# A change to a kernel

A Trainium2 kernel in Tile. Each change is traced through the code before it is run; then its result is given, and at the end why.

## The inputs

From the reference program:

~~~python
kernel_name = 'mk_xattn_seq_d1_seqx_r4_088bf2'
_drawn_inputs = setup_inputs
def setup_inputs(seed: int=0):
    np.random.seed(seed)
    _w = jnp.asarray
    def _rec_inputs():
        import jax
        import jax.numpy as jnp
        _rk = jax.random.key(seed)
        x = -0.000719 + 1.001 * jax.random.normal(jax.random.fold_in(_rk, 1), (8, 112, 320), jnp.float32)
        _lenS = 112 - jax.random.randint(jax.random.fold_in(_rk, 7), (8,), 0, max(1, 112 // 4) + 1, jnp.int32)
        _lenS2 = 375 - jax.random.randint(jax.random.fold_in(_rk, 8), (8,), 0, max(1, 375 // 4) + 1, jnp.int32)
        _ctx_2048P = jax.random.normal(jax.random.fold_in(_rk, 11), (8, 16, 512), jnp.float32)
        _ctx_2048c = jax.random.dirichlet(jax.random.fold_in(_rk, 511), 0.3 * jnp.ones((16,), jnp.float32), (8, 375))
        _ctx_2048t = jnp.einsum('bsk,bkd->bsd', _ctx_2048c, _ctx_2048P)
        _ctx_2048t = _ctx_2048t * jax.lax.rsqrt(jnp.mean(jnp.square(_ctx_2048t)) + 1e-12) * 0.953939
        ctx_2048 = 0.00257118 + 0.99863 * (_ctx_2048t + 0.3 * jax.random.normal(jax.random.fold_in(_rk, 611), (8, 375, 512), jnp.float32))
        fside_S_0 = jax.random.uniform(jax.random.fold_in(_rk, 12), (112,), jnp.float32, 0.0, 0.999706)
        return (x, ctx_2048, fside_S_0)
    x, ctx_2048, fside_S_0 = _rec_inputs()
    def _L0_xattn_setup():
        import jax, jax.numpy as jnp
        import numpy as np
        HEADS = 20
        NUM_TOKENS = 4
        IP_SCALE = 1.0
        SEM_SCALE = 0.5
        RESCALE = 1.0
        EPS = 1e-12
        def _l2norm(x, axis=-1):
            n = jnp.sqrt(jnp.sum(x * x, axis=axis, keepdims=True))
            return x / jnp.maximum(n, EPS)
        key = jax.random.key(seed)
        ks = jax.random.split(key, 10)
        B, S, C = (2, 256, 320)
        T, E = (81, 512)
        inp = {'hidden_states': jax.random.normal(ks[0], (B, S, C), jnp.float32), 'encoder_hidden_states': jax.random.normal(ks[1], (B, T, E), jnp.float32), 'spatial_mask': jax.random.uniform(ks[2], (S,), jnp.float32), 'W_q': jax.random.normal(ks[3], (C, C), jnp.float32) * C ** (-0.5), 'W_k': jax.random.normal(ks[4], (E, C), jnp.float32) * E ** (-0.5), 'W_v': jax.random.normal(ks[5], (E, C), jnp.float32) * E ** (-0.5), 'W_k_ip': jax.random.normal(ks[6], (E, C), jnp.float32) * E ** (-0.5), 'W_v_ip': jax.random.normal(ks[7], (E, C), jnp.float32) * E ** (-0.5), 'W_out': jax.random.normal(ks[8], (C, C), jnp.float32) * C ** (-0.5), 'b_out': jnp.zeros((C,), jnp.float32)}
        return inp
    _L0_xattn_all = _L0_xattn_setup()
    _L0_xattn_in = {k: v for k, v in _L0_xattn_all.items() if k in ('W_q', 'W_k', 'W_v', 'W_k_ip', 'W_v_ip', 'W_out', 'b_out')}
    del _L0_xattn_all
    return {'x': x, 'ctx_2048': ctx_2048, 'fside_S_0': fside_S_0, 'L0_xattn_W_q': _L0_xattn_in['W_q'], 'L0_xattn_W_k': _L0_xattn_in['W_k'], 'L0_xattn_W_v': _L0_xattn_in['W_v'], 'L0_xattn_W_k_ip': _L0_xattn_in['W_k_ip'], 'L0_xattn_W_v_ip': _L0_xattn_in['W_v_ip'], 'L0_xattn_W_out': _L0_xattn_in['W_out'], 'L0_xattn_b_out': _L0_xattn_in['b_out']}
def setup_inputs(seed=0):
    import zlib
    import numpy as np
    out = dict(_drawn_inputs(seed))
    spreads = {'L0_xattn_b_out': (0.0, 0.1)}
    factors = {}
    for name, (base, spread) in spreads.items():
        noise = np.random.default_rng([zlib.crc32(name.encode()), seed]).standard_normal(out[name].shape)
        drawn = base * np.exp(spread * noise) if base else spread * noise
        out[name] = jnp.asarray(drawn.astype(out[name].dtype))
    for name, factor in factors.items():
        out[name] = (out[name] * factor).astype(out[name].dtype)
    return out
~~~

## The kernel

This version passes the check below.

~~~python
from contextlib import ExitStack
import concourse.bass as bass
import concourse.tile as tile
from concourse import mybir
from concourse.masks import make_identity
from concourse._compat import with_exitstack
F32 = mybir.dt.float32
AF = mybir.ActivationFunctionType
ALU = mybir.AluOpType
AX = mybir.AxisListType
HEADS = 20
NIP = 4
SEM_SCALE = 0.5
EPS = 1e-12
@with_exitstack
def kernel_body(
    ctx: ExitStack,
    tc: tile.TileContext,
    x: bass.AP,
    ehs: bass.AP,
    smask: bass.AP,
    w_q: bass.AP,
    w_k: bass.AP,
    w_v: bass.AP,
    w_k_ip: bass.AP,
    w_v_ip: bass.AP,
    w_out: bass.AP,
    b_out: bass.AP,
    out: bass.AP,
):
    nc = tc.nc
    P = 128
    B, S, C = x.shape
    T, E = ehs.shape[1:]
    H = HEADS
    D = C // H
    TT = T - NIP
    NT = (T + P - 1) // P
    TP = NT * P
    NE = E // P
    HC = P // D
    NC = (C + P - 1) // P
    CP = NC * P
    FULL = C // P
    REST = C - FULL * P
    RG = 32
    HN = H * NIP
    VW = NIP + 1 + D
    UW = TT + VW
    UV = UW - D
    SCALE = D ** -0.5
    N = B * NIP
    GROUP = 4
    NG = H // GROUP
    BLK = TP // RG
    QN = P // RG
    WC = [UW - c * P for c in range(NT)]
    GCOL = [sum(WC[:c]) for c in range(NT + 1)]
    GW = GCOL[NT]
    UCOL = QN * GW
    assert (H, D, NC, NT, P) == (20, 16, 3, 3, 128) and RG == 2 * D
    groups = [[i * HC + 2 * a + r for a in range(GROUP)] for i in range(2) for r in range(2)]
    groups.append([2 * HC + a for a in range(GROUP)])
    const = ctx.enter_context(tc.tile_pool(name="const", bufs=1))
    io = ctx.enter_context(tc.tile_pool(name="io", bufs=2))
    work = ctx.enter_context(tc.tile_pool(name="work", bufs=2))
    small = ctx.enter_context(tc.tile_pool(name="small", bufs=3))
    dram = ctx.enter_context(tc.tile_pool(name="dram", bufs=2, space=bass.MemoryType.DRAM))
    ps_qd = ctx.enter_context(tc.tile_pool(name="ps_qd", bufs=4, space=bass.MemoryType.PSUM))
    ps_sc = ctx.enter_context(tc.tile_pool(name="ps_sc", bufs=2, space=bass.MemoryType.PSUM))
    ps_mm = ctx.enter_context(tc.tile_pool(name="ps_mm", bufs=2, space=bass.MemoryType.PSUM))
    def bank(name, spare=False):
        if spare:
            return ps_sc.tile([P, 512], F32, tag="sc", name=name)
        return ps_mm.tile([P, 512], F32, tag="mm", name=name)
    engines = {mybir.EngineType.PE, mybir.EngineType.SP, mybir.EngineType.DVE}
    ctx.enter_context(tc.manual_schedule(engines=engines))
    prologue = ctx.enter_context(ExitStack())
    prologue.enter_context(tc.manual_schedule())
    x_sb = const.tile([S, B, C], F32, tag="x_sb", name="x_sb")
    wq_sb = const.tile([P, NC, CP], F32, tag="wq_sb", name="wq_sb")
    wk_sb = const.tile([P, NE, CP], F32, tag="wk_sb", name="wk_sb")
    wv_sb = const.tile([P, NE, C + REST], F32, tag="wv_sb", name="wv_sb")
    wip = work.tile([P, UCOL], F32, tag="u", name="wip")
    wkip_sb = wip[:, : NE * CP].rearrange("p (e f) -> p e f", f=CP)
    wvip_sb = wip[:, NE * CP : NE * (CP + C)].rearrange("p (e f) -> p e f", f=C)
    wo_sb = const.tile([P, NC, C], F32, tag="wo_sb", name="wo_sb")
    ip_sb = const.tile([N, E], F32, tag="ip_sb", name="ip_sb")
    sm_sb = const.tile([S, 1], F32, tag="sm_sb", name="sm_sb")
    bias_sb = const.tile([S, C], F32, tag="bias_sb", name="bias_sb")
    def load_channels(eng, t, w):
        eng.dma_start(t[:, :FULL, :C], w[: FULL * P, :].rearrange("(i p) f -> p i f", p=P))
        eng.dma_start(t[:REST, FULL, :C], w[FULL * P :, :])
    def load_embed(eng, t, w):
        eng.dma_start(t[:, :, :C], w.rearrange("(e p) f -> p e f", p=P))
    def spread(eng, t):
        v = t[:, :, FULL * P :].rearrange("p k (a r d) -> p k a r d", r=2, d=D)
        for a in (3, 2, 1):
            eng.tensor_copy(v[:, :, a, 0, :], v[:, :, a // 2, a % 2, :])
        eng.memset(v[:, :, :, 1, :], 0.0)
    def load_ctx(b):
        ct = io.tile([P, NT, E], F32, tag="ct", name=f"ct_{b}")
        for c in range(NT):
            rows = min(P, T - c * P)
            some = rows - rows % 16
            nc.sync.dma_start(ct[:some, c, :], ehs[b, c * P : c * P + some, :])
            if some < rows:
                nc.sync.dma_start(ct[some:rows, c, :], ehs[b, c * P + some : c * P + rows, :])
        return ct
    loaded = {0: load_ctx(0)}
    nc.scalar.dma_start(ip_sb, ehs[:, TT:, :])
    wv_in = work.tile([P, BLK, P], F32, tag="xgT", name="wv_in")
    wv_in = wv_in.rearrange("p j k -> p (j k)")[:, : NE * C].rearrange("p (e f) -> p e f", f=C)
    load_embed(nc.sync, wv_in, w_v)
    nc.sync.dma_start(x_sb[:, 0, :], x[0])
    load_channels(nc.sync, wq_sb, w_q)
    load_embed(nc.sync, wk_sb, w_k)
    loaded[1] = load_ctx(1)
    ident = const.tile([P, P], F32, tag="ident", name="ident")
    make_identity(nc, ident)
    nc.gpsimd.memset(wq_sb[REST:, FULL, :], 0.0)
    half = const.tile([P, P], F32, tag="half", name="half")
    nc.gpsimd.memset(half, 1.0)
    for q in range(QN):
        nc.gpsimd.memset(half[q * RG : (q + 1) * RG, q * RG : (q + 1) * RG], 0.5)
    hmask = const.tile([P, HC], F32, tag="hmask", name="hmask")
    nc.vector.tensor_reduce(
        hmask, ident.rearrange("p (h d) -> p h d", d=D), AX.X, ALU.add
    )
    nc.vector.tensor_scalar_mul(hmask, hmask, SCALE)
    emask = const.tile([P, 2], F32, tag="emask", name="emask")
    nc.vector.tensor_reduce(
        emask, hmask.rearrange("p (g r) -> p r g", r=2), AX.X, ALU.add
    )
    ug = const.tile([P, GCOL[NT]], F32, tag="ug", name="ug")
    for c in range(NT):
        nc.gpsimd.memset(ug[:, GCOL[c + 1] - D - 1 : GCOL[c + 1] - D], 1.0)
        nc.gpsimd.memset(ug[:, GCOL[c + 1] - D : GCOL[c + 1]], 0.0)
    NX = 2
    x_ring = []
    for i in range(NX):
        xt = const.tile([P, QN, TP], F32, tag=f"xg_{i}", name=f"xg_{i}")
        nc.gpsimd.memset(xt, 0.0)
        x_ring.append(xt)
    attn_ring = []
    for i in range(2):
        attn_ring.append(const.tile([S, CP], F32, tag=f"attn_{i}", name=f"attn_{i}"))
    k3 = const.tile([P, NT, GROUP, 2, D], F32, tag="k3", name="k3")
    def more_constants():
        nc.gpsimd.memset(k3[:, :, :, 1, :], 0.0)
        nc.gpsimd.memset(wo_sb[REST:, FULL, :], 0.0)
        for at in attn_ring:
            nc.gpsimd.memset(at[:, C:], 0.0)
    ipT = const.tile([P, NE, N], F32, tag="ipT", name="ipT")
    ipnT = const.tile([P, NE, N], F32, tag="ipnT", name="ipnT")
    kip = const.tile([P, NC, N], F32, tag="kip", name="kip")
    kipb = const.tile([P, NC, HC, NIP], F32, tag="kipb", name="kipb")
    vipd = dram.tile([N, C], F32, tag="vipd", name="vipd", bufs=1)
    vipx = dram.tile([2, H, NIP, C], F32, tag="vipx", name="vipx", bufs=1)
    def order_values():
        wv_by = wv_sb[:, :, :C].rearrange("p e (a g d) -> p e a g d", g=NG, d=D)
        for i in range(FULL):
            nc.vector.tensor_copy(
                wv_by[:, :, :, 2 * i : 2 * i + 2, :],
                wv_in[:, :, i * P : (i + 1) * P].rearrange("p e (a r d) -> p e a r d", r=2, d=D),
            )
        nc.vector.tensor_copy(
            wv_by[:, :, :, 2 * FULL, :],
            wv_in[:, :, FULL * P :].rearrange("p e (a d) -> p e a d", d=D),
        )
    def normalised_prompts():
        sq = work.tile([N, E], F32, tag="ipn", name="ipsq", bufs=1)
        ss = small.tile([N, 1], F32, tag="ipss", name="ipss", bufs=1)
        nc.vector.tensor_tensor_reduce(
            out=sq, in0=ip_sb, in1=ip_sb, scale=1.0, scalar=0.0, op0=ALU.mult, op1=ALU.add,
            accum_out=ss,
        )
        nc.vector.tensor_scalar_max(ss, ss, EPS * EPS)
        rn = small.tile([N, 1], F32, tag="iprn", name="iprn", bufs=1)
        nc.scalar.activation(rn, ss, AF.Sqrt)
        nc.vector.reciprocal(rn, rn)
        ipn = work.tile([N, E], F32, tag="ipn", name="ipn", bufs=1)
        nc.vector.tensor_scalar(ipn, ip_sb, rn, 0.5, op0=ALU.mult, op1=ALU.mult)
        yield
        for src, dst, n in ((ipn, ipnT, "n"), (ip_sb, ipT, "r")):
            ps = bank(f"ps_ipT{n}")
            for e in range(NE):
                nc.tensor.transpose(
                    ps[:, e * N : (e + 1) * N], src[:, e * P : (e + 1) * P], ident[:N, :N]
                )
            nc.vector.tensor_copy(
                dst, ps[:, : NE * N].rearrange("p (e n) -> p e n", n=N)
            )
        yield
    def prompt_projections():
        spread(nc.gpsimd, wkip_sb)
        for i in range(NC):
            ps = bank(f"ps_kip{i}")
            for e in range(NE):
                nc.tensor.matmul(
                    ps[:, :N],
                    wkip_sb[:, e, i * P : (i + 1) * P],
                    ipT[:, e, :],
                    start=(e == 0),
                    stop=(e == NE - 1),
                )
            nc.scalar.copy(kip[:, i, :], ps[:, :N])
            nc.vector.tensor_tensor(
                kipb[:, i],
                kip[:, i, :NIP].unsqueeze(1).to_broadcast([P, HC, NIP]),
                hmask.unsqueeze(2).to_broadcast([P, HC, NIP]),
                ALU.mult,
            )
            yield
        ps = bank("ps_vip")
        for e in range(NE):
            nc.tensor.matmul(
                ps[:N, :C], ipT[:, e, :], wvip_sb[:, e, :], start=(e == 0), stop=(e == NE - 1)
            )
        vip = work.tile([N, C], F32, tag="vip", name="vip", bufs=1)
        nc.scalar.copy(vip, ps[:N, :C])
        yield
        nc.sync.dma_start(vipd, vip)
        yield
    queries = {}
    pairs = [[0]] + [list(range(b, min(b + 2, B))) for b in range(1, B, 2)]
    def project_queries(bs):
        n = len(bs)
        xT = work.tile([P, NC, 2 * S], F32, tag="xT", name=f"xT_{bs[0]}", bufs=1)
        qm = work.tile([P, NC, 2, 2 * S], F32, tag="qm", name=f"qm_{bs[0]}", bufs=2)
        qT = const.tile([P, NC, S], F32, tag="qT", name="qT") if bs[0] == 0 else None
        for j, b in enumerate(bs):
            queries[b] = (qT, qm, j)
        nc.gpsimd.memset(xT[REST:, FULL, :], 0.0)
        for i in range(NC):
            cn = min(P, C - i * P)
            if bs[0] == 0:
                ps = ps_qd.tile([P, 512], F32, tag="qd", name=f"ps_x_0_{i}")
            else:
                ps = bank(f"ps_x_{bs[0]}_{i}", spare=bs[0] > 1 and i > 0)
            for j, b in enumerate(bs):
                nc.tensor.transpose(
                    ps[:cn, j * S : (j + 1) * S], x_sb[:, b, i * P : i * P + cn], ident[:S, :S]
                )
            nc.scalar.copy(xT[:cn, i, : n * S], ps[:cn, : n * S])
            yield
        for i in range(NC):
            ps = bank(f"ps_q_{bs[0]}_{i}")
            for j in range(NC):
                nc.tensor.matmul(
                    ps[:, : n * S],
                    wq_sb[:, j, i * P : (i + 1) * P],
                    xT[:, j, : n * S],
                    start=(j == 0),
                    stop=(j == NC - 1),
                )
            for r in range(2 if i < FULL else 1):
                nc.vector.tensor_scalar_mul(
                    qm[:, i, r, : n * S], ps[:, : n * S], emask[:, r : r + 1]
                )
            if qT is not None:
                nc.scalar.copy(qT[:, i, :], ps[:, :S])
            yield
    st = {}
    def load_next(b):
        if 2 <= b < B:
            loaded[b] = load_ctx(b)
    def begin(b):
        s = st[b] = dict(ct=loaded.pop(b))
        s["ctxT"] = work.tile([P, NE, TP], F32, tag="ctxT", name=f"ctxT_{b}")
        nc.gpsimd.memset(s["ctxT"][:, :, T:], 0.0)
        s["kT"] = work.tile([P, NC, T], F32, tag="kT", name=f"kT_{b}")
        s["vext"] = work.tile([P, NT, C + REST], F32, tag="vext", name=f"vext_{b}", bufs=1)
        s["k3"] = k3
        s["vd"] = dram.tile([TP, C], F32, tag="vd", name=f"vd_{b}")
        s["u"] = work.tile([P, UCOL], F32, tag="u", name=f"u_{b}")
        s["vr"] = work.tile([P, BLK, NG, D], F32, tag="vr", name=f"vr_{b}")
        s["ipl"] = work.tile([S, H, NIP], F32, tag="ipl", name=f"ipl_{b}")
        s["ss"] = work.tile([S, H], F32, tag="ss", name=f"ss_{b}")
        s["pvs"] = work.tile([S, H, VW], F32, tag="pvs", name=f"pvs_{b}")
        s["vip"] = work.tile([S, NIP, H, D], F32, tag="vipb", name=f"vip_{b}")
    def region(b, c):
        u = st[b]["u"].rearrange("p (q w) -> p q w", w=GW)
        return u[:, :, GCOL[c] : GCOL[c + 1]]
    def transposed_context(b):
        begin(b)
        s = st[b]
        ct, ctxT = s["ct"], s["ctxT"]
        for c in range(NT):
            rows = min(P, TT - c * P)
            ps = bank(f"ps_c_{b}_{c}", spare=b > 1 and c > 0)
            for e in range(NE):
                nc.tensor.transpose(
                    ps[:, e * P : e * P + rows],
                    ct[:rows, c, e * P : (e + 1) * P],
                    ident[:rows, :rows],
                )
            o = ctxT[:, :, c * P : c * P + rows]
            i = ps.rearrange("p (e t) -> p e t", t=P)[:, :, :rows]
            if c % 2 and b < 1:
                nc.vector.tensor_copy(o, i)
            else:
                nc.scalar.copy(o, i)
            yield
    def awake(n, end=False):
        ps = bank(f"ps_w_{n}", spare=not end)
        for _ in range(n):
            nc.tensor.matmul(ps[:, :P], ident, ident, start=True, stop=True)
    def first_gram():
        ctxT = st[0]["ctxT"]
        banks = []
        for c in range(NT):
            banks.append(ps_qd.tile([P, 512], F32, tag="qd", name=f"ps_g_0_{c}"))
            if c == NT - 1:
                nc.gpsimd.tensor_copy(ctxT[:, :, TT:T], ipnT[:, :, :NIP])
            c0, c1 = c * P, min(c * P + P, T)
            for r in range(c + 1):
                for e in range(NE):
                    nc.tensor.matmul(
                        banks[r][:, c0 - r * P : c1 - r * P],
                        ctxT[:, e, r * P : (r + 1) * P],
                        ctxT[:, e, c0:c1],
                        start=(e == 0),
                        stop=(e == NE - 1),
                    )
                if c == NT - 1:
                    doubled(banks[r], r)
                yield
    def doubled(ps, c):
        t0 = c * P
        k = min(P, TT - t0)
        g = ug[:, GCOL[c] : GCOL[c] + T - t0]
        nc.scalar.mul(g, ps[:, : T - t0], 2.0)
        nc.gpsimd.tensor_tensor(g[:, :k], g[:, :k], half[:, :k], ALU.mult)
    def gram(b):
        ctxT = st[b]["ctxT"]
        nc.gpsimd.tensor_copy(ctxT[:, :, TT:T], ipnT[:, :, b * NIP : (b + 1) * NIP])
        for c in range(NT):
            t0 = c * P
            ps = bank(f"ps_g_{b}_{c}")
            for e in range(NE):
                nc.tensor.matmul(
                    ps[:, : T - t0],
                    ctxT[:, e, t0 : t0 + P],
                    ctxT[:, e, t0:T],
                    start=(e == 0),
                    stop=(e == NE - 1),
                )
            doubled(ps, c)
            yield
    def gram_to_groups(b, blocks):
        for q in blocks:
            for a in range(GROUP):
                nc.sync.dma_start(
                    st[b]["u"][a * RG : (a + 1) * RG, q * GW : (q + 1) * GW],
                    ug[q * RG : (q + 1) * RG, :],
                )
    def keys(b):
        s = st[b]
        if b > 0:
            nc.gpsimd.tensor_copy(s["kT"][:, :, TT:], kip[:, :, b * NIP : (b + 1) * NIP])
        for i in range(NC):
            ps = bank(f"ps_k_{b}_{i}")
            if 0 < b < B - 1 and i == FULL:
                for c in range(NT):
                    rows = min(P, TT - c * P)
                    nc.tensor.transpose(
                        ps[:, c * P : c * P + rows],
                        s["k3"][:rows, c].rearrange("p a r d -> p (a r d)"),
                        ident[:rows, :rows],
                    )
                nc.scalar.copy(s["kT"][:, i, :TT], ps[:, :TT])
                yield
                return
            for e in range(NE):
                nc.tensor.matmul(
                    ps[:, :TT],
                    wk_sb[:, e, i * P : (i + 1) * P],
                    s["ctxT"][:, e, :TT],
                    start=(e == 0),
                    stop=(e == NE - 1),
                )
            nc.scalar.copy(s["kT"][:, i, :TT], ps[:, :TT])
            yield
    def last_keys(b, ps):
        s = st[b]
        for e in range(NE):
            if e == NE // 2:
                yield
            nc.tensor.matmul(
                ps[:, :TT],
                wk_sb[:, e, FULL * P :],
                s["ctxT"][:, e, :TT],
                start=(e == 0),
                stop=(e == NE - 1),
            )
        nc.scalar.copy(s["kT"][:, FULL, :TT], ps[:, :TT])
        yield
    def values(b):
        s = st[b]
        ctxT, vext = s["ctxT"], s["vext"]
        w = C + REST if 0 < b < B - 1 else C
        for c in range(NT):
            ps = bank(f"ps_v_{b}_{c}")
            for e in range(NE):
                nc.tensor.matmul(
                    ps[:, :w],
                    ctxT[:, e, c * P : (c + 1) * P],
                    wv_sb[:, e, :w],
                    start=(e == 0),
                    stop=(e == NE - 1),
                )
            nc.scalar.copy(vext[:, c, :w], ps[:, :w])
            if w > C and c == NT - 1:
                nc.gpsimd.tensor_copy(
                    s["k3"][:, :, :, 0, :],
                    vext[:, :, C:].rearrange("p c (a d) -> p c a d", d=D),
                )
            yield
    def values_to_dram(b, eng, c0=0, c1=NT):
        eng.dma_start(
            st[b]["vd"][c0 * P : c1 * P].rearrange("(c p) x -> p c x", p=P),
            st[b]["vext"][:, c0:c1, :C],
        )
    def values_to_groups(b):
        s = st[b]
        w = NG * D
        for a in range(GROUP):
            nc.sync.dma_start(
                s["vr"][a * RG : (a + 1) * RG].rearrange("p j g d -> p j (g d)"),
                s["vd"][:, a * w : (a + 1) * w].rearrange("(j i) x -> i j x", i=RG),
            )
    def prompt_values(b):
        nc.sync.dma_start(
            st[b]["vip"].rearrange("p n h d -> p (n h d)"),
            vipd[b * NIP : (b + 1) * NIP, :].rearrange("n c -> (n c)").partition_broadcast(S),
        )
    def prompt_values_by_head():
        nc.sync.dma_start(
            vipx,
            vipd[N - 2 * NIP :, :]
            .rearrange("(b n) c -> b n c", n=NIP)
            .unsqueeze(1)
            .to_broadcast([2, H, NIP, C]),
        )
    def load_prompt_values_by_head():
        t = io.tile([P, NT, E], F32, tag="ct", name="bd")
        st[B - 1]["xb"] = t[:S, 2, :C]
        bd = t[:HN, :2, :CP]
        nc.sync.dma_start(bd[:, :, :C], vipx.rearrange("b h n c -> (h n) b c"))
        return bd
    def own_channels(bd):
        nc.gpsimd.memset(bd[:, :, C:], 0.0)
        v = bd[:, :, :C].rearrange("p b (h d) -> p b h d", d=D)
        for sign, base in ((1, 0), (-1, NIP - 1)):
            nc.gpsimd.affine_select(
                out=v,
                in_=v,
                compare_op=ALU.is_ge,
                fill=0.0,
                base=base,
                pattern=[[0, 2], [-sign * NIP, H], [0, D]],
                channel_multiplier=sign,
            )
    def placed(b, g):
        s = st[b]
        for c in range(NT):
            nc.gpsimd.tensor_copy(
                region(b, c)[:, :, UV - c * P :], s["vr"][:, c * QN : (c + 1) * QN, g, :]
            )
    def prompt_logits(b):
        s = st[b]
        qT = queries[b][0]
        ps = bank(f"ps_ip_{b}")
        for i in range(NC):
            heads = slice(0, HC, 1) if i < FULL else slice(0, HC, 2)
            hn = min(HC, H - i * HC)
            nc.tensor.matmul(
                ps[:S, i * HC * NIP : (i * HC + hn) * NIP],
                qT[:, i, :],
                kipb[:, i, heads, :],
                start=True,
                stop=True,
            )
        nc.scalar.copy(s["ipl"], ps[:S, :HN].rearrange("p (h n) -> p h n", n=NIP))
        yield
    def scores(b, g, a, early=False, ps=None):
        s = st[b]
        _, qm, j = queries[b]
        i, r = g // 2, g % 2
        if early and (g + a // 2) % 2:
            ps = ps_qd.tile([P, 512], F32, tag="qd", name=f"ps_s_{b}_{g}_{a}")
        elif ps is None:
            ps = ps_sc.tile([P, 512], F32, tag="sc", name=f"ps_s_{b}_{g}_{a}")
        w = T if b > 0 else TT
        nc.tensor.matmul(
            ps[:S, :w],
            qm[a * RG : (a + 1) * RG, i, r, j * S : (j + 1) * S],
            s["kT"][a * RG : (a + 1) * RG, i, :w],
            start=True,
            stop=True,
        )
        s["sc", g, a] = ps
    def probabilities(b, g, a):
        s = st[b]
        ps = s.pop(("sc", g, a))
        nmx = small.tile([S, 1], F32, tag="nmx", name=f"nmx_{b}_{g}_{a}", bufs=4)
        nc.vector.tensor_reduce(nmx, ps[:S, :TT], AX.X, ALU.max, negate=True)
        if ("p", g) not in s:
            s["p", g] = work.tile([S, GROUP, TT], F32, tag="p", name=f"p_{b}_{g}", bufs=3)
        p = s["p", g][:, a, :]
        nc.scalar.activation(p, ps[:S, :TT], AF.Exp, bias=nmx)
        if b > 0:
            nc.scalar.copy(s["ipl"][:, groups[g][a], :], ps[:S, TT:T])
        xg = x_ring[(b * NG + g) % NX]
        nc.sync.dma_start(
            xg[a * RG : a * RG + S // QN, :, :TT], p
        )
    def transposed(b, g):
        xg = x_ring[(b * NG + g) % NX]
        xT = work.tile([P, BLK, P], F32, tag="xgT", name=f"xgT_{b}_{g}")
        nc.vector.transpose(
            xT.rearrange("p j (k q) -> p q j k", q=QN),
            xg.rearrange("p q (j k) -> p q j k", k=RG),
        )
        st[b]["xT", g] = xT
    def multiplied(b, g):
        s = st[b]
        xT = s.pop(("xT", g))
        banks = []
        for a in range(GROUP):
            if b == B - 1 and g % 2 and g < NG - 1:
                banks.append(bank(f"ps_qd_{b}_{g}_{a}", spare=a > 1))
            else:
                banks.append(ps_qd.tile([P, 512], F32, tag="qd", name=f"ps_qd_{b}_{g}_{a}"))
        for j in range(BLK):
            c, q = j // QN, j % QN
            for a in range(GROUP):
                nc.tensor.matmul(
                    banks[a][:S, j * RG : UW],
                    xT[a * RG : (a + 1) * RG, j, :S],
                    region(b, c)[a * RG : (a + 1) * RG, q, q * RG :],
                    start=(j == 0),
                    stop=(j == BLK - 1),
                )
            yield
        s["qd", g] = banks
    def value_sums(b, g, a0=0):
        s = st[b]
        for h, ps in list(zip(groups[g], s["qd", g]))[a0:]:
            nc.scalar.copy(s["pvs"][:, h, :], ps[:S, TT:UW])
    def shared(b, g, n):
        s = st[b]
        some = list(enumerate(zip(groups[g], s["qd", g])))[:n]
        if b == B - 1:
            t = work.tile([P, NE, TP], F32, tag="ctxT", name=f"shared_{b}_{g}")
            prods = [t[:S, a, :TT] for a, _ in some]
        else:
            t = work.tile([S, NIP, H, D], F32, tag="wv", name=f"shared_{b}_{g}", bufs=1)
            t = t.rearrange("p n h d -> p (n h d)")
            prods = [t[:, a * TP : a * TP + TT] for a, _ in some]
        p = s["p", g]
        for a, (h, ps) in some:
            if b == B - 1:
                nc.scalar.copy(s["pvs"][:, h, :], ps[:S, TT:UW])
            nc.scalar.copy(prods[a], ps[:S, :TT])
        yield
        for a, _ in some:
            nc.gpsimd.tensor_tensor(prods[a], prods[a], p[:, a, :], ALU.mult)
        yield
        for a, (h, _) in some:
            nc.scalar.activation(prods[a], prods[a], AF.Copy, accum_out=s["ss"][:, h : h + 1])
        yield
    def reduced(b, g, a0=0):
        s = st[b]
        for a, (h, ps) in list(enumerate(zip(groups[g], s["qd", g])))[a0:]:
            junk = small.tile([S, TT], F32, tag="junk", name=f"junk_{b}_{h}", bufs=1)
            nc.vector.tensor_tensor_reduce(
                out=junk,
                in0=ps[:S, :TT],
                in1=s["p", g][:, a, :],
                scale=1.0,
                scalar=0.0,
                op0=ALU.mult,
                op1=ALU.add,
                accum_out=s["ss"][:, h : h + 1],
            )
        del s["p", g]
    def with_bias(b):
        nc.gpsimd.tensor_tensor(st[b]["xb"], x_sb[:, b, :], bias_sb, ALU.add)
    def finish(b, heads=(0, H), eng=None, late=False, bd=None):
        s = st[b]
        eng = eng or nc.gpsimd
        h0, h1 = heads
        n = h1 - h0
        part = slice(h0, h1)
        def sm(name):
            return small.tile([S, H], F32, tag=name, name=f"{name}_{b}_{h0}", bufs=1)[:, :n]
        def sm4(name):
            return small.tile([S, H, NIP], F32, tag=name, name=f"{name}_{b}_{h0}", bufs=1)[:, :n]
        def over_ip(t):
            return t.unsqueeze(2).to_broadcast([S, n, NIP])
        pvs = s["pvs"][:, part]
        if not late:
            if "xb" not in s:
                s["xb"] = work.tile([S, C], F32, tag="xb", name=f"xb_{b}", bufs=1)
                with_bias(b)
        z = pvs[:, :, NIP]
        z2 = sm("z2")
        nc.vector.scalar_tensor_tensor(z2, z, EPS * EPS, z, ALU.mult, ALU.mult)
        rn = sm("rn")
        nc.vector.tensor_tensor(rn, s["ss"][:, part], z2, ALU.max)
        zr = sm("zr")
        attn = attn_ring[b % 2]
        ah = attn[:, :C].rearrange("p (h d) -> p h d", d=D)[:, part]
        def divided():
            eng.tensor_tensor(
                ah, pvs[:, :, NIP + 1 :], zr.unsqueeze(2).to_broadcast([S, n, D]), ALU.mult
            )
        if bd is not None:
            nc.vector.reciprocal(zr, z)
            divided()
        yield
        nc.scalar.activation(rn, rn, AF.Sqrt)
        nc.scalar.preload_act_table(AF.Exp)
        if bd is None:
            nc.vector.reciprocal(zr, z)
            divided()
        yield
        nc.vector.reciprocal(rn, rn)
        fu = sm4("fu")
        nc.vector.tensor_tensor(fu, pvs[:, :, :NIP], over_ip(rn), ALU.mult)
        nc.vector.scalar_tensor_tensor(fu, fu, SEM_SCALE, s["ipl"][:, part], ALU.mult, ALU.add)
        mx = sm("mx")
        nc.vector.tensor_reduce(mx, fu, AX.X, ALU.max)
        nc.vector.tensor_tensor(fu, fu, over_ip(mx), ALU.subtract)
        yield
        ex = sm4("ex")
        nc.scalar.activation(ex, fu, AF.Exp)
        yield
        sx = sm("sx")
        nc.vector.tensor_reduce(sx, ex, AX.X, ALU.add)
        rx = sm("rx")
        nc.vector.reciprocal(rx, sx)
        w = sm4("w")
        nc.vector.scalar_tensor_tensor(w, ex, sm_sb, over_ip(rx), ALU.mult, ALU.mult)
        yield
        i0, i1 = h0 * D // P, -(-h1 * D // P)
        if bd is not None:
            ps = bank(f"ps_wT_{b}")
            nc.tensor.transpose(
                ps[: n * NIP, :S], w.rearrange("s h n -> s (h n)"), ident[:S, :S]
            )
            wT = work.tile([P, NE, TP], F32, tag="ctxT", name=f"wT_{b}")[:, 0, :S]
            nc.scalar.copy(wT[: n * NIP], ps[: n * NIP, :S])
            yield
            ps = bank(f"ps_a_{b}_{h0}")
            for i in range(i0, i1):
                o = ps[:, i * S : (i + 1) * S]
                nc.tensor.matmul(
                    o, attn[:, i * P : (i + 1) * P], ident[:S, :S], start=True, stop=False
                )
                nc.tensor.matmul(
                    o,
                    bd[: n * NIP, i * P : (i + 1) * P],
                    wT[: n * NIP],
                    start=False,
                    stop=True,
                )
            aT = work.tile([P, NC, S], F32, tag="aT", name=f"aT_{b}_{h0}")
            nc.scalar.copy(
                aT[:, i0:i1], ps[:, i0 * S : i1 * S].rearrange("p (i s) -> p i s", s=S)
            )
            yield
            s["o"] = bank(f"ps_o_{b}", spare=True)
            for i in range(i0, i1):
                nc.tensor.matmul(
                    s["o"][:S, :C], aT[:, i, :], wo_sb[:, i, :], start=(i == 0), stop=(i == NC - 1)
                )
            if h1 < H:
                yield
                return
            yield
        else:
            yield from prompt_sums_and_projection(
                b, s, eng, part, n, h0, h1, i0, i1, w, attn, ah, late
            )
        ob = work.tile([S, C], F32, tag="ob", name=f"ob_{b}", bufs=1)
        nc.vector.tensor_tensor(ob, s["o"][:S, :C], s["xb"], ALU.add)
        yield
        nc.sync.dma_start(out[b], ob)
        del st[b]
        yield
    def prompt_sums_and_projection(b, s, eng, part, n, h0, h1, i0, i1, w, attn, ah, late):
        wv = work.tile([S, NIP, H, D], F32, tag="wv", name=f"wv_{b}_{h0}", bufs=1)[:, :, :n]
        eng.tensor_tensor(
            wv,
            s["vip"][:, :, part],
            w.rearrange("p h n -> p n h").unsqueeze(3).to_broadcast([S, NIP, n, D]),
            ALU.mult,
        )
        if late:
            ips = small.tile([S, GROUP, D], F32, tag="ips", name=f"ips_{b}", bufs=1)
            nc.vector.tensor_reduce(ips, wv.rearrange("p n h d -> p h d n"), AX.X, ALU.add)
            nc.vector.tensor_tensor(ah, ah, ips, ALU.add)
        else:
            eng.tensor_tensor(wv[:, :2], wv[:, :2], wv[:, 2:], ALU.add)
            eng.tensor_tensor(ah, ah, wv[:, 0], ALU.add)
            eng.tensor_tensor(ah, ah, wv[:, 1], ALU.add)
        yield
        ps = bank(f"ps_a_{b}_{h0}", spare=not late)
        for i in range(i0, i1):
            nc.tensor.transpose(
                ps[:, i * S : (i + 1) * S], attn[:, i * P : (i + 1) * P], ident[:S, :S]
            )
        aT = work.tile([P, NC, S], F32, tag="aT", name=f"aT_{b}_{h0}")
        nc.scalar.copy(
            aT[:, i0:i1], ps[:, i0 * S : i1 * S].rearrange("p (i s) -> p i s", s=S)
        )
        yield
        if not late:
            s["o"] = bank(f"ps_o_{b}")
        ps = s["o"]
        for i in range(i0, i1):
            nc.tensor.matmul(
                ps[:S, :C], aT[:, i, :], wo_sb[:, i, :], start=(i == 0), stop=(i == NC - 1)
            )
        yield
    def drain(*gens):
        for gen in gens:
            for _ in gen:
                pass
    LEAD = 2
    steps = [(b, g) for b in range(B) for g in range(NG)]
    gens = {}
    def run(key, make, pieces=1):
        if key not in gens:
            gens[key] = make()
        for _ in range(pieces):
            next(gens[key], None)
    def between(b, g):
        nb = b + 1
        new = nb < B
        first = [bs for bs in pairs if bs[0] == (nb if b == 0 else nb + 1)]
        rest = [bs for bs in pairs if bs[0] == nb]
        if g == 0:
            if new:
                run(("g", nb), lambda: gram(nb), 3)
            if b == 0:
                run(("pp",), prompt_projections, NC + 1)
            if b > 0 and new:
                run(("f", b - 1), lambda: finish(b - 1))
        if g == 1:
            if new:
                run(("v", nb), lambda: values(nb), 2)
            for bs in first if b == 0 else ():
                run(("q", bs[0]), lambda: project_queries(bs), 3)
        if g == 2 and new:
            run(("v", nb), None)
            run(("k", nb), lambda: keys(nb))
            for bs in first if b == 0 else ():
                run(("q", bs[0]), None)
        if g == 2 and b > 0 and new:
            run(("f", b - 1), None, 2)
        if g == 3:
            if new:
                run(("k", nb), None, 1)
            for bs in first if b > 0 else ():
                run(("q", bs[0]), lambda: project_queries(bs), 3)
            if b == 0:
                run(("t", b), lambda: prompt_logits(b))
            if nb < B - 1:
                run(("k", nb), None, 1)
            if b > 0 and new:
                run(("f", b - 1), None)
            for bs in rest:
                run(("q", bs[0]), None)
        if g == 4:
            if nb + 1 < B:
                run(("c", nb + 1), lambda: transposed_context(nb + 1))
            if b > 0 and new:
                run(("f", b - 1), None, 2)
            if nb + 1 < B:
                run(("c", nb + 1), None, 2)
            for bs in (first if b > 0 else []) + rest:
                run(("q", bs[0]), None)
    prompts = normalised_prompts()
    context = transposed_context(0)
    products = first_gram()
    next(prompts)
    awake(4)
    next(context)
    awake(3)
    next(context)
    next(products)
    next(prompts)
    next(context)
    order_values()
    drain(products)
    gram_to_groups(0, range(QN))
    run(("v", 0), lambda: values(0))
    run(("q", 0), lambda: project_queries(pairs[0]), 3)
    run(("v", 0), None, 2)
    values_to_dram(0, nc.scalar)
    spread(nc.gpsimd, wq_sb)
    nc.gpsimd.tensor_copy(wv_sb[:, :, C:], wk_sb[:, :, FULL * P : C])
    spread(nc.gpsimd, wk_sb)
    run(("q", 0), None)
    run(("k", 0), lambda: keys(0))
    run(("q", 0), None)
    for a in range(GROUP):
        scores(0, 0, a, early=True)
        probabilities(0, 0, a)
    run(("q", 0), None)
    values_to_groups(0)
    for a in range(GROUP):
        scores(0, 1, a, early=True)
        probabilities(0, 1, a)
    load_embed(nc.sync, wkip_sb, w_k_ip)
    load_embed(nc.sync, wvip_sb, w_v_ip)
    nc.sync.dma_start(x_sb[:, 1:5, :], x[1:5].rearrange("b s c -> s b c"))
    load_channels(nc.sync, wo_sb, w_out)
    nc.sync.dma_start(sm_sb, smask.unsqueeze(1))
    nc.sync.dma_start(bias_sb, b_out.partition_broadcast(S))
    nc.sync.dma_start(x_sb[:, 5:, :], x[5:].rearrange("b s c -> s b c"))
    transposed(0, 0)
    placed(0, 0)
    run(("k", 0), None, 2)
    drain(transposed_context(1))
    more_constants()
    prologue.close()
    ctx.enter_context(tc.manual_schedule(engines=engines | {mybir.EngineType.Activation}))
    for n, (b, g) in enumerate(steps[:-NG]):
        coming = steps[n + LEAD]
        for j, _ in enumerate(multiplied(b, g)):
            for a in {0: (2, 3), 6: (0, 1)}.get(j, ()):
                scores(*coming, a)
                if j == 0:
                    probabilities(*coming, a)
            if j == 2:
                transposed(*steps[n + 1])
                if 1 <= g <= 3:
                    gram_to_groups(b + 1, {1: (0,), 2: (2,), 3: (3,)}[g])
                if g in (1, 2) and b > 0:
                    run(("f", b - 1), None)
        value_sums(b, g)
        if g == 2 and b > 0:
            run(("f", b - 1), None)
        for a in (0, 1):
            probabilities(*coming, a)
        if n == len(steps) - NG - 1:
            sums = shared(b, g, GROUP // 2)
            next(sums)
            reduced(b, g, 2)
        else:
            reduced(b, g)
        placed(*steps[n + 1])
        if g == 0 and b > 1:
            run(("f", b - 2), None)
        if g == 0:
            load_next(b + 2)
        elif g == 1:
            gram_to_groups(b + 1, (1,))
        elif g == 3:
            values_to_groups(b + 1)
        if g == 1 and b == 0:
            run(("pp",), None)
        if (b, g) == (B - 3, 1):
            prompt_values_by_head()
        if (b, g) == (B - 2, 1):
            bd = load_prompt_values_by_head()
        if g == NG - 1 and b < B - 2:
            prompt_values(b)
        between(b, g)
        if g == 1:
            values_to_dram(b + 1, nc.sync, 0, 2)
        if g == 2:
            values_to_dram(b + 1, nc.sync, 2)
    ctx.enter_context(
        tc.manual_schedule(
            engines=engines | {mybir.EngineType.Activation, mybir.EngineType.Pool}
        )
    )
    next(sums)
    b = B - 1
    before = ("f", b - 1)
    def coming(g, heads):
        for a in heads:
            if g == 1:
                ps = ps_qd.tile([P, 512], F32, tag="qd", name=f"ps_s_{b}_{g + LEAD}_{a}")
            else:
                ps = bank(f"ps_s_{b}_{g + LEAD}_{a}", spare=a > 1)
            scores(b, g + LEAD, a, ps=ps)
            probabilities(b, g + LEAD, a)
    for g in range(NG):
        if g == 1:
            keys3 = last_keys(b, ps_qd.tile([P, 512], F32, tag="qd", name=f"ps_k_{b}_{FULL}"))
            next(keys3)
            coming(g, (3, 0))
            next(keys3)
            run(before, lambda: finish(b - 1, bd=bd[:, 0]))
        places = {0: {0: (2, 3), 1: (0, 1)}, 1: {0: (1, 2)}, 2: {0: (3, 0), 1: (1, 2)}}.get(g, {})
        for j, _ in enumerate(multiplied(b, g)):
            coming(g, places.get(j, ()))
            if j != 2:
                continue
            if g < LEAD:
                drain(sums)
            if g + 1 < NG:
                transposed(b, g + 1)
            if g == 2:
                run(before, None)
            if g == 3:
                run(before, None)
        ahead = sums
        if g < NG - 1:
            n = GROUP - 1 if g <= LEAD else 1
            sums = shared(b, g, n)
            next(sums)
            reduced(b, g, n)
            if g <= LEAD:
                value_sums(b, g, n)
            placed(b, g + 1)
            next(sums)
        if g == 0:
            own_channels(bd)
            with_bias(b)
            run(("f", b - 2), None)
        if g == 1:
            prompt_values(b)
        if g == 2:
            run(before, None, 2)
            drain(ahead)
            nc.scalar.preload_act_table(AF.Sqrt)
        if g == 3:
            drain(ahead)
            drain(sums)
            value_sums(b, g, n)
            first = finish(b, (0, FULL * HC), bd=bd[:, 1])
            for _ in range(3):
                next(first)
    next(first)
    run(before, None)
    nc.scalar.preload_act_table(AF.Sqrt)
    run(before, None)
    awake(3, end=True)
    run(before, None)
    reduced(b, g)
    value_sums(b, g)
    last = finish(b, (FULL * HC, H), nc.vector, late=True)
    next(last)
    next(first)
    next(last)
    next(first)
    for _ in range(2):
        next(last)
    for _ in range(2):
        next(first)
    for _ in range(4):
        next(last)
    drain(gens[before])
    drain(first)
    drain(last)
_INS = [
    "x",
    "ctx_2048",
    "fside_S_0",
    "L0_xattn_W_q",
    "L0_xattn_W_k",
    "L0_xattn_W_v",
    "L0_xattn_W_k_ip",
    "L0_xattn_W_v_ip",
    "L0_xattn_W_out",
    "L0_xattn_b_out",
]
_OUTS = [((8, 112, 320), "float32")]
def kernel(**inputs):
    import numpy as _np
    import concourse.bacc as _bacc
    import concourse.tile as _tile
    from concourse import mybir as _mybir
    from concourse.bass_utils import run_bass_kernel_spmd as _run
    nc = _bacc.Bacc("TRN2", target_bir_lowering=False, num_devices=1)
    arrays, args = {}, []
    for name in _INS:
        a = _np.ascontiguousarray(inputs[name])
        arrays[f"in_{name}_dram"] = a
        args.append(
            nc.dram_tensor(
                f"in_{name}_dram", a.shape, _mybir.dt.from_np(a.dtype), kind="ExternalInput"
            ).ap()
        )
    for i, (shape, dtype) in enumerate(_OUTS):
        dt = _mybir.dt.from_np(_np.dtype(dtype))
        args.append(nc.dram_tensor(f"out_{i}_dram", shape, dt, kind="ExternalOutput").ap())
    with _tile.TileContext(nc) as tc:
        kernel_body(tc, *args)
    r = _run(nc, [arrays], core_ids=[0])
    got = tuple(r.results[0][f"out_{i}_dram"] for i in range(len(_OUTS)))
    return got[0]
~~~

## The check

Each version is built for the chip and then run in the instruction-level simulator with its race detector on. The run must end, and the outputs must be finite and agree with the reference within bounds. A version can fail by a data race, a semaphore race, a deadlock, NaN or inf, wrong values, a read of memory that it has not written, or a refusal by the build. The simulator fills memory that was never written with NaN and refuses most reads of bytes that still belong to an earlier tile. Tile gives a tile its slot at its first write; tiles of one tag take their slots in the order in which the code first writes them, while other ready work may be reordered; a deadlock over slots is found when the kernel is built. The race detector takes semaphore waits and drains, with what follows from them, as order. Queue order serves between TensorE's matmuls and transposes, except in the row-tile case below; on another engine it does not order a compute instruction's write after an earlier compute instruction's read, whatever the distance. It also counts as data races, when nothing orders them, two engines on one PSUM bank and 32-partition quadrant, reads included; two matmuls from different row tiles of one tiling mode into one bank and quadrant; and two Pool instructions in which different Q7 cores both read or both write the same 16 partitions, the cores being counted from each operand's start partition. A wait on an engine's compute instruction covers its earlier compute instructions. Most reads of SBUF or PSUM bytes last written under another tensor's name are refused, padding included.

## Change 1, to the kernel above

~~~diff
--- before.py
+++ after.py
@@ -571,9 +571,9 @@
         for a, (h, _) in some:
             nc.scalar.activation(prods[a], prods[a], AF.Copy, accum_out=s["ss"][:, h : h + 1])
         yield
-    def reduced(b, g, a0=0):
-        s = st[b]
-        for a, (h, ps) in list(enumerate(zip(groups[g], s["qd", g])))[a0:]:
+    def reduced(b, g, a0=0, a1=GROUP):
+        s = st[b]
+        for a, (h, ps) in list(enumerate(zip(groups[g], s["qd", g])))[a0:a1]:
             junk = small.tile([S, TT], F32, tag="junk", name=f"junk_{b}_{h}", bufs=1)
             nc.vector.tensor_tensor_reduce(
                 out=junk,
@@ -585,12 +585,13 @@
                 op1=ALU.add,
                 accum_out=s["ss"][:, h : h + 1],
             )
-        del s["p", g]
+        if a1 == GROUP:
+            del s["p", g]
     def with_bias(b):
         nc.gpsimd.tensor_tensor(st[b]["xb"], x_sb[:, b, :], bias_sb, ALU.add)
-    def finish(b, heads=(0, H), eng=None, late=False, bd=None):
-        s = st[b]
-        eng = eng or nc.gpsimd
+    def finish(b, heads=(0, H), bd=None):
+        s = st[b]
+        eng = nc.gpsimd
         h0, h1 = heads
         n = h1 - h0
         part = slice(h0, h1)
@@ -601,10 +602,9 @@
         def over_ip(t):
             return t.unsqueeze(2).to_broadcast([S, n, NIP])
         pvs = s["pvs"][:, part]
-        if not late:
-            if "xb" not in s:
-                s["xb"] = work.tile([S, C], F32, tag="xb", name=f"xb_{b}", bufs=1)
-                with_bias(b)
+        if "xb" not in s:
+            s["xb"] = work.tile([S, C], F32, tag="xb", name=f"xb_{b}", bufs=1)
+            with_bias(b)
         z = pvs[:, :, NIP]
         z2 = sm("z2")
         nc.vector.scalar_tensor_tensor(z2, z, EPS * EPS, z, ALU.mult, ALU.mult)
@@ -682,16 +682,14 @@
                 return
             yield
         else:
-            yield from prompt_sums_and_projection(
-                b, s, eng, part, n, h0, h1, i0, i1, w, attn, ah, late
-            )
+            yield from prompt_sums_and_projection(b, s, eng, part, n, h0, i0, i1, w, attn, ah)
         ob = work.tile([S, C], F32, tag="ob", name=f"ob_{b}", bufs=1)
         nc.vector.tensor_tensor(ob, s["o"][:S, :C], s["xb"], ALU.add)
         yield
         nc.sync.dma_start(out[b], ob)
         del st[b]
         yield
-    def prompt_sums_and_projection(b, s, eng, part, n, h0, h1, i0, i1, w, attn, ah, late):
+    def prompt_sums_and_projection(b, s, eng, part, n, h0, i0, i1, w, attn, ah):
         wv = work.tile([S, NIP, H, D], F32, tag="wv", name=f"wv_{b}_{h0}", bufs=1)[:, :, :n]
         eng.tensor_tensor(
             wv,
@@ -699,16 +697,11 @@
             w.rearrange("p h n -> p n h").unsqueeze(3).to_broadcast([S, NIP, n, D]),
             ALU.mult,
         )
-        if late:
-            ips = small.tile([S, GROUP, D], F32, tag="ips", name=f"ips_{b}", bufs=1)
-            nc.vector.tensor_reduce(ips, wv.rearrange("p n h d -> p h d n"), AX.X, ALU.add)
-            nc.vector.tensor_tensor(ah, ah, ips, ALU.add)
-        else:
-            eng.tensor_tensor(wv[:, :2], wv[:, :2], wv[:, 2:], ALU.add)
-            eng.tensor_tensor(ah, ah, wv[:, 0], ALU.add)
-            eng.tensor_tensor(ah, ah, wv[:, 1], ALU.add)
-        yield
-        ps = bank(f"ps_a_{b}_{h0}", spare=not late)
+        eng.tensor_tensor(wv[:, :2], wv[:, :2], wv[:, 2:], ALU.add)
+        eng.tensor_tensor(ah, ah, wv[:, 0], ALU.add)
+        eng.tensor_tensor(ah, ah, wv[:, 1], ALU.add)
+        yield
+        ps = bank(f"ps_a_{b}_{h0}", spare=True)
         for i in range(i0, i1):
             nc.tensor.transpose(
                 ps[:, i * S : (i + 1) * S], attn[:, i * P : (i + 1) * P], ident[:S, :S]
@@ -718,13 +711,90 @@
             aT[:, i0:i1], ps[:, i0 * S : i1 * S].rearrange("p (i s) -> p i s", s=S)
         )
         yield
-        if not late:
-            s["o"] = bank(f"ps_o_{b}")
+        s["o"] = bank(f"ps_o_{b}")
         ps = s["o"]
         for i in range(i0, i1):
             nc.tensor.matmul(
                 ps[:S, :C], aT[:, i, :], wo_sb[:, i, :], start=(i == 0), stop=(i == NC - 1)
             )
+        yield
+    def projected_prompts(bd):
+        k0 = FULL * HC * NIP
+        k = HN - k0
+        ps = bank("ps_bT", spare=True)
+        nc.tensor.matmul(
+            ps[:REST, :k],
+            bd[k0:HN, FULL * P : C],
+            ident[k0:HN, k0:HN],
+            start=True,
+            stop=True,
+        )
+        bT = work.tile([P, NC, S], F32, tag="aT", name="bT")
+        nc.scalar.copy(bT[:REST, 0, :k], ps[:REST, :k])
+        yield
+        ps = bank("ps_bw", spare=True)
+        nc.tensor.matmul(
+            ps[:k, :C], bT[:REST, 0, :k], wo_sb[:REST, FULL, :], start=True, stop=True
+        )
+        bw = work.tile([S, C], F32, tag="xb", name="bw", bufs=1)
+        nc.scalar.copy(bw[:k], ps[:k, :C])
+        st[B - 1]["bw"] = bw[:k]
+        yield
+    def last_heads(b):
+        s = st[b]
+        h0, n = FULL * HC, GROUP
+        part = slice(h0, H)
+        def sm(name, *shape):
+            return small.tile([S, n, *shape], F32, tag=f"{name}l", name=f"{name}_last", bufs=1)
+        def over_ip(t):
+            return t.unsqueeze(2).to_broadcast([S, n, NIP])
+        pvs = s["pvs"][:, part]
+        z = pvs[:, :, NIP]
+        z2, rn, zr = sm("z2"), sm("rn"), sm("zr")
+        nc.vector.scalar_tensor_tensor(z2, z, EPS * EPS, z, ALU.mult, ALU.mult)
+        nc.vector.tensor_tensor(rn, s["ss"][:, part], z2, ALU.max)
+        nc.vector.reciprocal(zr, z)
+        attn = attn_ring[b % 2]
+        nc.vector.tensor_tensor(
+            attn[:, :C].rearrange("p (h d) -> p h d", d=D)[:, part],
+            pvs[:, :, NIP + 1 :],
+            zr.unsqueeze(2).to_broadcast([S, n, D]),
+            ALU.mult,
+        )
+        nc.scalar.activation(rn, rn, AF.Sqrt)
+        nc.scalar.preload_act_table(AF.Exp)
+        yield
+        nc.vector.reciprocal(rn, rn)
+        fu, ex, w = sm("fu", NIP), sm("ex", NIP), sm("w", NIP)
+        nc.vector.tensor_tensor(fu, pvs[:, :, :NIP], over_ip(rn), ALU.mult)
+        nc.vector.scalar_tensor_tensor(fu, fu, SEM_SCALE, s["ipl"][:, part], ALU.mult, ALU.add)
+        mx, sx, rx = sm("mx"), sm("sx"), sm("rx")
+        nc.vector.tensor_reduce(mx, fu, AX.X, ALU.max)
+        nc.vector.tensor_tensor(fu, fu, over_ip(mx), ALU.subtract)
+        nc.scalar.activation(ex, fu, AF.Exp)
+        nc.vector.tensor_reduce(sx, ex, AX.X, ALU.add)
+        nc.vector.reciprocal(rx, sx)
+        nc.vector.scalar_tensor_tensor(w, ex, sm_sb, over_ip(rx), ALU.mult, ALU.mult)
+        yield
+        ps = bank(f"ps_a_{b}_{h0}")
+        nc.tensor.transpose(ps[:, :S], attn[:, FULL * P :], ident[:S, :S])
+        aT = work.tile([P, NC, S], F32, tag="aT", name=f"aT_{b}_{h0}")
+        nc.scalar.copy(aT[:, FULL, :], ps[:, :S])
+        nc.tensor.matmul(
+            s["o"][:S, :C], aT[:, FULL, :], wo_sb[:, FULL, :], start=False, stop=False
+        )
+        yield
+        k = n * NIP
+        ps = bank(f"ps_wT_{b}_{h0}")
+        nc.tensor.transpose(ps[:k, :S], w.rearrange("s h n -> s (h n)"), ident[:S, :S])
+        wT = small.tile([S, S], F32, tag="wTl", name="wT_last", bufs=1)
+        nc.scalar.copy(wT[:k], ps[:k, :S])
+        nc.tensor.matmul(s["o"][:S, :C], wT[:k], s["bw"], start=False, stop=True)
+        yield
+        ob = work.tile([S, C], F32, tag="ob", name=f"ob_{b}", bufs=1)
+        nc.vector.tensor_tensor(ob, s["o"][:S, :C], s["xb"], ALU.add)
+        nc.sync.dma_start(out[b], ob)
+        del st[b]
         yield
     def drain(*gens):
         for gen in gens:
@@ -926,8 +996,6 @@
             own_channels(bd)
             with_bias(b)
             run(("f", b - 2), None)
-        if g == 1:
-            prompt_values(b)
         if g == 2:
             run(before, None, 2)
             drain(ahead)
@@ -939,28 +1007,25 @@
             first = finish(b, (0, FULL * HC), bd=bd[:, 1])
             for _ in range(3):
                 next(first)
+    value_sums(b, g)
     next(first)
+    late = projected_prompts(bd[:, 1])
     run(before, None)
+    next(late)
+    run(before, None)
+    next(late)
+    reduced(b, g, 0, 1)
+    next(first)
+    next(first)
     nc.scalar.preload_act_table(AF.Sqrt)
     run(before, None)
-    awake(3, end=True)
-    run(before, None)
-    reduced(b, g)
-    value_sums(b, g)
-    last = finish(b, (FULL * HC, H), nc.vector, late=True)
+    reduced(b, g, 1)
+    next(first)
+    last = last_heads(b)
     next(last)
     next(first)
-    next(last)
-    next(first)
-    for _ in range(2):
-        next(last)
-    for _ in range(2):
-        next(first)
-    for _ in range(4):
-        next(last)
+    drain(last)
     drain(gens[before])
-    drain(first)
-    drain(last)
 _INS = [
     "x",
     "ctx_2048",
~~~

### Trace

1. The diff, hunk by hunk.
   - `reduced` gains `a1`, and `del s["p", g]` runs only when `a1 == GROUP`.
   - `finish` loses `eng` and `late`. It makes an `xb` tile whenever `"xb" not in s`.
   - `prompt_sums_and_projection` loses its `late` branch.
   - `projected_prompts(bd)` is new. It uses two `sc` banks, one `aT` tile and one `work` tile `bw` under tag `xb`, `bufs=1`.
   - `last_heads(b)` is new. It uses new `small` tags ending in `l`, `mm` banks, `aT` and `ob`, and adds into `s["o"]`.
   - `prompt_values(b)` is dropped for the last batch.
   - The tail is reordered: `value_sums` is earlier, `late` is interleaved, `reduced` is split 0:1 and 1:4, and `awake` is gone. `drain(last)` now comes before `drain(gens[before])`.

2. Split of `reduced`. At the tail g = 4 and b = 7. `reduced(b, g, 0, 1)` handles head 16 and keeps `s["p", 4]`. `reduced(b, g, 1)` handles heads 17 to 19 and then deletes it. Each column of `ss` is written once, before `last_heads` reads `s["ss"][:, 16:20]`. The early `value_sums(b, g)` fills `pvs` for the same heads. This place closes.

3. Operands of the first new matmul. k0 = 2*8*4 = 64, HN = 80 and k = 16. `bd[64:80, 256:320]` is [16, 64] and `ident[64:80, 64:80]` is [16, 16]; both start at partition 64. The output is [64, 16] on partitions 0 to 63. The identity block is diagonal, so the result is the transposed slice. `own_channels` has already masked `bd`. Closed.

4. Second new matmul. `bT[:64, 0, :16]` against `wo_sb[:64, 2, :]` gives [16, 320], which is 1280 bytes and fits a 2 KiB bank. In `last_heads`, `wT[:16]` times `bw` adds the prompt part. The algebra is w·(V·W_out), the same sum as before. REST = 64 covers exactly the channels of heads 16 to 19. Values agree.

5. Accumulation in `s["o"]` of batch 7. `first` issues i = 0 with start and i = 1 without, both with stop false. `last_heads` adds i = 2 with start false, then `bw` with stop true. The bank is a separate tile, so no other group clears its bits. Is `first` far enough along? It takes 3 steps in the loop, then 1, 2, 1 and 1, which makes 8. Step 8 is the one that makes `s["o"]` and its matmuls, and it precedes the second step of `last`. Closed.

6. `aT` slots, two of them. The first writes come in the order `bT`, `aT_6`, `aT_7_0`, `aT_7_16`. `aT_7_0` needs `bT` free, and the `ps_bw` matmul, issued earlier, is its last reader. `aT_7_16` needs `aT_6` free, and the projection of batch 6 is issued in the third tail run. Both close.

7. The `xb` slot, one only. Who holds it when `bw` is written? `load_prompt_values_by_head` gives batch 7 an `xb` inside a `ct` tile, but `st[6]` has none. So `finish(6, bd=bd[:, 0])` makes `xb_6` with tag `xb`, `bufs=1`, and `with_bias(6)` writes it. Its last reader is `nc.vector.tensor_tensor(ob, s["o"][:S, :C], s["xb"], ALU.add)`.

8. Steps of `before` by hand. The yields of `finish(6)` are: 1 after `divided`, 2 after Sqrt, 3 after the subtraction, 4 after `ex`, 5 after `w`, 6 after the `wT` copy, 7 after the `aT` copy, 8 after the `ps_o_6` matmuls, 9 after the `ob` addition and 10 after the store. In the loop, g = 1 takes 1, g = 2 takes 1 inside and 2 at the end, and g = 3 takes 1. That totals 5. The tail then takes one run to 6, `next(late)`, one run to 7, and a second `next(late)`, which writes `bw`. One more run reaches 8. The addition is step 9, and it is reached only in `drain(gens[before])`, after `drain(last)`.

9. Can `bw` get its slot without that addition? `nc.scalar.copy(bw[:k], ps[:k, :C])` is the first write of `bw`, so it takes the slot then, and must wait for `xb_6`'s last reader on Vector. Both tiles carry tag `xb` with `bufs=1` in `work`, so no second slot exists.

10. Can Vector reach the `ob_6` addition while that copy waits? At the tail the manual schedule covers PE, SP, DVE, Activation and Pool, so each keeps written order. Before the addition, Vector has the `last_heads` line `nc.vector.reciprocal(rn, rn)`. It reads what `nc.scalar.activation(rn, rn, AF.Sqrt)` writes, and that activation is behind the `bw` copy on Scalar. The Trainium skill also describes the ScalarE and VectorE queues as strict FIFO. The circle is: `bw` copy waits for the `xb_6` release, that for the `ob_6` addition, that for the earlier `reciprocal`, that for Sqrt, and that for the `bw` copy.

11. Does other work break the circle? The manual order forbids lifting the addition over `last_heads`. Later `last_heads` lines add more links: `reduce(sx, ex)` on Vector reads Scalar's `ex`, and `s["o"]` takes `wT` from a Scalar copy. The PE side also reads `bw` for batch 7's output before Vector's `ob_7` addition, which itself precedes `ob_6`. No link depends on timing.

12. Remaining places. `ob_7` is written before `ob_6`; its slot frees when its store ends, so that pair has no cycle. In `sc`, `ps_bT` and `ps_bw` have Scalar readers and then make room for `ps_o_6` and `ps_o_7`; the wait on `ps_bw` merely joins the same circle. The removed `prompt_values(7)` leaves `vip` of batch 7 with no writer, and nothing reads it now. The small tiles add well under 1 KiB per partition. Every operand is legal for its engine.

13. Weighing. Values, groups and operands hold up, while the single `xb` slot makes a circle that is certain on every schedule and lies ahead of any output. The build's slot allocation should find it as a deadlock.

Verdict before the run: it deadlocks (chance of passing: 3 in 100).

### Result

The version deadlocked.

~~~text
DeadlockException: Deadlock detected!
Tile bw_5570 (needed by I-5571, InstTensorCopy from kernel.py::740) is waiting for a slot of tag 'xb' of pool 'work' (bufs=1); all of that tag's slots are held by xb_6_5187.
If the tiles on a line above must be live at the same time, raise bufs= for their tag or give some of them another tag.
  line 1061, in kernel: with _tile.TileContext(nc) as tc:
~~~

## Trying a fix

Steps 7 to 10 found this fault: `bw_5570`, first written by the copy `I-5571`, needs the `xb` slot of pool `work`, `bufs=1`, held by `xb_6_5187`. A repair must take `bw` off that slot; the prologue's `vip` slot is idle, while draining batch 6 earlier would reorder the tail.

~~~diff
--- before.py
+++ after.py
@@ -737,5 +737,5 @@
             ps[:k, :C], bT[:REST, 0, :k], wo_sb[:REST, FULL, :], start=True, stop=True
         )
-        bw = work.tile([S, C], F32, tag="xb", name="bw", bufs=1)
+        bw = work.tile([N, C], F32, tag="vip", name="bw", bufs=1)
         nc.scalar.copy(bw[:k], ps[:k, :C])
         st[B - 1]["bw"] = bw[:k]
~~~

`bw` needs 16 partitions and 320 columns; the `vip` slot is [32, 320], so no space is added. Its only earlier tile is last read by the store to `vipd` in batch 0, so the copy no longer waits for the `ob_6` addition. Both `sc` banks then free in order for `ps_o_6` and `ps_o_7`. What remains is a space total or a race that the deadlock hid, such as the K = 16 matmul into `s["o"]`, although the `wT` copy orders it after the earlier ones. Chance of passing: 88 in 100.

The patched version passed the check.

The patched version passed in the simulator and was not run on a chip. This confirms that moving `bw` to the `vip` slot breaks the circle, and that space and the K = 16 matmul hold. It cures the fault for the check, keeps the whole change and adds no order. Two phrases are false. "A repair must take `bw` off that slot" is too strict: a second slot, by a larger `bufs=` for the tag as the message offers, would also remove the wait, though whether it fits in space was not tried. The other is "the prologue's `vip` slot". `prompt_projections` writes that tile in the batch 0 loop, after `prologue.close()`. No other place needs mending.

## Why change 1 failed

The rule that decides comes from the code and the message: with `bufs=1`, a new tile's first write waits for the last use of the slot's holder, so nothing ordered before that use may need the new write. Before the change `xb_6` was the last tile written in its slot: batch 7 kept its `xb` in a `ct` tile, and `late=True` made none. The late addition of batch 6 therefore held up no later tile of that slot.

On a chip. The build stops while the instructions are being ordered, so no program exists and nothing reaches a chip.

The trace in hindsight. Steps 7 to 10 decided it, and their counts stand: five steps of batch 6 in the loop, then three tail runs to 8. The message confirms the slot and its holder but does not print the Vector and Scalar links, which follow from the written order. One remark is false: step 13 puts the circle ahead of any output, but in written order the stores of batches 0 to 5 come before it; only those of batches 6 and 7 come after. The verdict does not rest on it. The values of steps 3 to 5, which the deadlock left unrun, agreed with the reference in the patched version.

To carry over. When a new tile borrows a tag whose slots are all held and the order is manual, find the last use of the tile whose slot it must take. Then check that nothing ordered before that use needs the new tile's first write or anything queued behind it.
